# A change to a kernel

A Trainium2 kernel in raw Bass. Each change is traced through the code before it is run; then its result is given, and at the end why.

## The inputs

From the reference program:

~~~python
kernel_name = 'mk_gnn_preln_d4_gnn_r16_d4c8c2'
~~~

The reference program's inputs, by name, type and shape:

~~~text
x: float32 [6250, 128]
src: int32 [100000]
dst: int32 [100000]
L0_gnn_W: float32 [128, 128]
L0_gnn_attn_l: float32 [2, 64]
L0_gnn_attn_r: float32 [2, 64]
L0_gnn_bias: float32 [128]
L0_gnn_gamma: float32 [128]
L0_gnn_beta: float32 [128]
L1_gnn_W1: float32 [128, 256]
L1_gnn_att_src1: float32 [4, 64]
L1_gnn_att_dst1: float32 [4, 64]
L1_gnn_bias1: float32 [256]
L1_gnn_W2: float32 [256, 128]
L1_gnn_att_src2: float32 [1, 128]
L1_gnn_att_dst2: float32 [1, 128]
L1_gnn_bias2: float32 [128]
L2_gnn_W1l: float32 [128, 128]
L2_gnn_b1l: float32 [128]
L2_gnn_W1r: float32 [128, 128]
L2_gnn_W2l: float32 [128, 128]
L2_gnn_b2l: float32 [128]
L2_gnn_W2r: float32 [128, 128]
L3_gnn_Wq_w: float32 [128, 256]
L3_gnn_Wq_b: float32 [256]
L3_gnn_Wk_w: float32 [128, 256]
L3_gnn_Wk_b: float32 [256]
L3_gnn_Wo_w: float32 [1280, 128]
L3_gnn_Wo_b: float32 [128]
~~~

## The kernel

This version passes the check below. Parts that the changes do not touch are left out, as marked.

~~~python
import numpy as np
import concourse.bass as bass
from concourse import mybir
F32 = mybir.dt.float32
BF16 = mybir.dt.bfloat16
I32 = mybir.dt.int32
U32 = mybir.dt.uint32
I16 = mybir.dt.int16
ALU = mybir.AluOpType
ACT = mybir.ActivationFunctionType
AX = mybir.AxisListType.X
ds = bass.ds
P = 128
N = 6250
E = 100000
D = 128
NBLK = -(-N // P)
NPAD = NBLK * P
TAIL_NODES = N - (NBLK - 1) * P
ROWT = 7
ROWE = ROWT * P
# ... lines 22 to 28 stand in the diff
HALF = RING // 2
CHUNK = 16
NCHUNK = NT // CHUNK
GCOLS = 392
NEG = -1.0e38
# ... lines 34 to 40 stand in the diff
        self.sem = nc.alloc_semaphore(name)
        self.past = 0
    def ended(self, n):
        self.past += n
class Carve:
    def __init__(self, ap):
        self.ap = ap
        self.at = 0
    def take(self, shape, dt=F32):
        n = int(np.prod(shape))
        words = n if dt in (F32, I32, U32) else -(-n // 2)
        words += words % 2
        v = self.ap[:, self.at:self.at + words]
        self.at += words
        assert self.at <= self.ap.shape[1], (self.at, self.ap.shape)
        if dt != F32:
            v = v.bitcast(dt)
        v = v[:, 0:n]
        if len(shape) == 2:
            v = v.rearrange("p (a b) -> p a b", b=shape[1])
        elif len(shape) == 3:
            v = v.rearrange("p (a b c) -> p a b c", b=shape[1], c=shape[2])
        return v
class Mem:
    pass
def allocate(nc):
    m = Mem()
    def sb(name, free, dt=F32):
        return nc.alloc_sbuf_tensor(name, [P, free], dt)[:, :]
# ... lines 70 to 72 left out
    m.dst_f = sb("dst_f", NT)
# ... lines 74 to 78 left out
    m.ident_b = sb("ident_b", P, BF16)
    m.ones = sb("ones", P)
    m.zero = sb("zero", 512, BF16)
    m.mask = sb("mask", NBLK)
# ... lines 83 to 89 stand in the diff
    m.seg_start = sb("seg_start", ROWE)
    m.seg_inside = sb("seg_inside", ROWE)
    m.head_keep = sb("head_keep", ROWE)
# ... lines 93 to 100 stand in the diff
    m.agg = nc.alloc_psum_tensor("agg", [P, 2, 512], F32)[:, :, :]
    m.pa = nc.alloc_psum_tensor("pa", [P, 512], F32)[:, :]
    m.pb = nc.alloc_psum_tensor("pb", [P, 512], F32)[:, :]
    m.kv = nc.alloc_psum_tensor("kv", [P, 512], F32)[:, :]
    m.vs = nc.alloc_psum_tensor("vs", [P, 512], F32)[:, :]
    m.gathered = [Signal(nc, f"gathered{i}") for i in range(RING)]
    m.rows_ready = Signal(nc, "rows_ready")
    m.rows_free = Signal(nc, "rows_free")
    m.onehot_ready = Signal(nc, "onehot_ready")
    m.onehot_free = Signal(nc, "onehot_free")
    m.agg_done = Signal(nc, "agg_done")
    m.agg_free = Signal(nc, "agg_free")
    m.vec_to_pe = Signal(nc, "vec_to_pe")
# ... lines 114 to 116 left out
    m.stored = Signal(nc, "stored")
    m.loaded = Signal(nc, "loaded")
    m.idx_copied = Signal(nc, "idx_copied")
    m.vec_to_store = Signal(nc, "vec_to_store")
# ... lines 121 to 131 left out
    m.qk_loaded = Signal(nc, "qk_loaded")
    m.qk_used = Signal(nc, "qk_used")
    m.moved = Signal(nc, "moved")
    m.sums_read = Signal(nc, "sums_read")
# ... lines 136 to 143 stand in the diff
def flat(ap):
    return ap.rearrange("p a b -> p (a b)")
def split3(v, src, hi, mid, lo, rest):
    v.tensor_copy(hi, src)
    v.drain()
    v.tensor_tensor(rest, src, hi, ALU.subtract)
    v.drain()
    v.tensor_copy(mid, rest)
    v.drain()
    v.tensor_tensor(lo, rest, mid, ALU.subtract)
    v.drain()
def setup(nc, m, src, dst):
# ... lines 156 to 177 left out
    off = c2.take([64])
    ptr = c2.take([NBLK])
    zero_f = c2.take([1024])
    R = ROWS
    def rows(line, a, n, lead=0):
# ... lines 183 to 185 left out
    with nc.Block() as block:
        @block.sync
        def _(sp):
# ... lines 189 to 199 left out
            for H in (2, 4, 1):
                flat_line = m.inj_line[H].rearrange("(a b) c -> a (b c)", a=112)
                width = flat_line.shape[1]
# ... lines 203 to 227 left out
        def _(v):
# ... lines 229 to 254 left out
            for n, (what, to) in enumerate(((src_f, m.src_idx), (hi_f, m.src_hi), (dst_r, m.dst_f))):
                for k in range(ROWT):
                    ps = (m.pa, m.pb)[(n * ROWT + k) % 2]
# ... lines 258 to 286 left out
            v.drain().then_inc(m.vec_to_pe.sem, 1)
            v.wait_ge(m.agg_done.sem, 2)
            v.tensor_copy(tot, m.pb[:, 64:64 + NBLK])
            v.memset(off, 0.0)
            v.drain()
# ... lines 292 to 302 stand in the diff
            v.drain()
            v.tensor_tensor(tot, tot, ptr, ALU.add)
# ... lines 305 to 310 left out
        def _(pe):
            pe.wait_ge(m.pool_to_vec.sem, 1)
            for n, what in enumerate((src_f, hi_f, dst_r)):
                for k in range(ROWT):
                    ps = (m.pa, m.pb)[(n * ROWT + k) % 2]
# ... lines 316 to 323 left out
            with pe.Fori(0, NT // 16) as j:
                for half in range(2):
                    pe.wait_ge(m.onehot_ready.sem, 2 * j + half + 1)
                    for i in range(half * 8, half * 8 + 8):
                        last = pe.matmul(m.pa[:, 0:NBLK], lo_hot[:, i, :], hi_hot[:, i, :], start=False, stop=True,
                                         skip_group_check=True)
                    last.then_inc(m.onehot_free.sem, 1)
            pe.matmul(m.pa[:, 0:1], m.zero[:, 0:P], m.zero[:, 0:1], start=False, stop=True,
                      skip_group_check=True).then_inc(m.agg_done.sem, 1)
# ... lines 333 to 345 left out
class NodeSteps:
    def __init__(self, b, sig, per_block):
        self.b, self.sig, self.per, self.n = b, sig, per_block, 0
    def give(self, ins):
        ins.then_inc(self.sig.sem, 1)
        self.n += 1
    def wait(self, eng):
        self.n += 1
        eng.wait_ge(self.sig.sem, self.sig.past + self.b * self.per + self.n)
def vec_layer_norm(v, x, out, stat, to_act, from_act, extra=None):
    v.bn_stats(stat[:, 0:6], x)
    v.drain()
    v.bn_aggr(stat[:, 6:8], stat[:, 0:6])
    v.drain()
    v.tensor_scalar(stat[:, 8:9], stat[:, 7:8], EPS, None, ALU.add)
    to_act.give(v.drain())
    from_act.wait(v)
    v.reciprocal(stat[:, 10:11], stat[:, 9:10])
    v.drain()
    v.tensor_scalar(out, x, stat[:, 6:7], stat[:, 10:11], ALU.subtract, ALU.mult)
    v.drain()
def act_layer_norm(a, stat, to_vec, from_vec):
    from_vec.wait(a)
    to_vec.give(a.activation(stat[:, 9:10], stat[:, 8:9], ACT.Sqrt))
class Layout:
# ... lines 371 to 389 stand in the diff
            self.ks = c.take([257])
# ... lines 391 to 397 left out
            self.wk = c.take([256])
# ... lines 399 to 421 stand in the diff
    elif i == 1:
        W.take([264]); w2x = W.take([2, 130]); bias = W.take([256])
    elif i == 2:
# ... lines 425 to 437 stand in the diff
            sp.sem_inc(m.rows_ready.sem, RING)
            with sp.Fori(0, NT // RING) as j:
                for s in range(RING):
                    sp.wait_ge(m.gathered[s].sem, m.gathered[s].past + j * 16 + 16)
                    sp.sem_inc(m.rows_ready.sem, 1)
# ... lines 443 to 458 left out
        def _(v):
            if layer3:
# ... lines 461 to 463 left out
                v.tensor_copy(L.vss[0:1, :, 0:128], m.vs[0:1, 0:256].rearrange("p (a b) -> p a b", b=128))
# ... lines 465 to 556 stand in the diff
                    to_pe.give(v.drain())
# ... lines 558 to 603 stand in the diff
                        to_pe.give(v.drain())
                        from_pe.wait(v)
# ... lines 606 to 618 left out
                        for h in range(2):
                            v.tensor_scalar(L.qn[:, h * D:(h + 1) * D], L.qk[:, h * D:(h + 1) * D], L.rd[:, h:h + 1],
                                            None, ALU.mult)
                            v.tensor_scalar(L.ks[:, h * D:(h + 1) * D], L.qk[:, 256 + h * D:256 + (h + 1) * D],
                                            L.rd[:, 2 + h:3 + h], None, ALU.mult)
                        v.tensor_copy(L.ks[:, 256:257], m.mask[:, ds(b, 1)])
# ... lines 625 to 665 stand in the diff
                to_vec = NodeSteps(b, m.act_to_vec, n_va)
                from_vec = NodeSteps(b, m.vec_to_act, n_va)
                if with_self:
                    s.wait_ge(m.self_used.sem, m.self_used.past + b + 1)
                    s.dma_start(L.self_rows[:, 0:width], m.table[i][ds(b * P, P), :]).then_inc(m.self_loaded.sem, 16)
                if layer3:
                    s.wait_ge(m.qk_used.sem, m.qk_used.past + b + 1)
                    s.dma_start(flat(L.qt), m.q_line[ds(b * P, P), :]).then_inc(m.qk_loaded.sem, 16)
                    s.dma_start(L.ks, m.k_line[ds(b * P, P), :]).then_inc(m.qk_loaded.sem, 16)
                for _n in range({0: 2, 2: 1, 4: 1}.get(i, 0)):
                    act_layer_norm(s, L.stat, to_vec, from_vec)
                if i == 4:
                    from_vec.wait(s)
# ... lines 679 to 686 stand in the diff
                if i == 4:
                    s.dma_start(m.q_line[ds(b * P, P), :], flat(L.qt)).then_inc(m.qk_used.sem, 16)
                    s.dma_start(m.k_line[ds(b * P, P), :], L.ks).then_inc(m.qk_used.sem, 16)
            if i == 4:
                s.wait_ge(m.qk_used.sem, m.qk_used.past + NBLK * 32 + 1)
            if i == 8:
                s.dma_start(out[0:(NBLK - 1) * P, :].rearrange("(b p) d -> p b d", p=P)[TAIL_NODES:P],
                            m.x[TAIL_NODES:P, 0:NBLK - 1, :]).then_inc(m.stored.sem, 16)
                s.wait_ge(m.stored.sem, m.stored.past + NBLK * 16 + 16)
            else:
                s.wait_ge(m.stored.sem, m.stored.past + NBLK * 16)
        @block.tensor
# ... lines 699 to 705 stand in the diff
                pe.sem_inc(m.qk_used.sem, 1)
            if layer3:
                pe.wait_ge(m.sums_read.sem, m.sums_read.past + 1)
# ... lines 709 to 755 stand in the diff
                    from_vec.wait(pe)
                    to_vec.give(pe.matmul(m.pb[:, 0:264], L.ht[:, 0, :], w_x, start=True, stop=True))
                elif i == 1:
                    from_vec.wait(pe)
# ... lines 760 to 764 left out
                elif i in (3, 4):
# ... lines 766 to 771 left out
                    if i == 4:
                        from_vec.wait(pe)
                        to_vec.give(pe.transpose(m.pa[:, 0:P], L.hs, m.ident))
                        from_vec.wait(pe)
                        pe.matmul(m.pb[:, 0:256], L.ht[:, 0, :], L.wq, start=True, stop=True)
                        pe.matmul(m.pb[:, 256:512], L.ht[:, 0, :], L.wk, start=True, stop=True)
# ... lines 778 to 788 stand in the diff
                    pe.wait_ge(m.qk_loaded.sem, m.qk_loaded.past + b * 32 + 32)
                    for h in range(2):
                        pe.matmul(m.pb[:, h * 129:(h + 1) * 129], L.qt[:, h, :], L.kvs[:, h, :], start=True, stop=False)
                        last = pe.matmul(m.pb[:, h * 129:(h + 1) * 129], m.ones[0:1, 0:P], L.vss[0:1, h, :],
                                         start=False, stop=True)
                    to_vec.give(last)
                    from_vec.wait(pe)
# ... lines 796 to 821 stand in the diff
    m.act_to_vec.ended(NBLK * n_va)
    m.vec_to_store.ended(NBLK)
# ... lines 824 to 830 stand in the diff
        m.qk_loaded.ended(32 * NBLK)
# ... lines 832 to 834 left out
def edge_weights(nc, m, i):
    H = (2, 4, 1)[i]
    with_self = i > 0
    c = Carve(m.shared)
    el = c.take([NT, H])
# ... lines 840 to 845 left out
    tab = c.take([3 * H, NBLK], BF16)
    tab_rest = c.take([H, NBLK])
    c.at = tail_at
# ... lines 849 to 853 left out
    last = c.take([8])
# ... lines 855 to 858 left out
    node_t = c.take([NBLK, H])
# ... lines 860 to 871 stand in the diff
    max_line, inj_line = m.max_line[H], m.inj_line[H]
    G = NBLK // 7
    with nc.Block() as block:
# ... lines 875 to 924 left out
        def _(v):
# ... lines 926 to 958 left out
            to_pe = [2 + n]
            from_pe = [n]
# ... lines 961 to 1011 left out
            v.drain().then_inc(m.vec_to_pool.sem, 1)
# ... lines 1013 to 1026 stand in the diff
            v.drain()
# ... lines 1028 to 1039 left out
            v.wait_ge(m.act_to_vec.sem, m.act_to_vec.past + (2 if with_self else 1))
            give_pe()
# ... lines 1042 to 1057 stand in the diff
            n = 0
            if with_self:
                s.wait_ge(m.vec_to_act.sem, m.vec_to_act.past + 1)
                s.activation(node_t, node_t, ACT.Exp).then_inc(m.act_to_vec.sem, 1)
# ... lines 1062 to 1065 left out
        def _(pe):
# ... lines 1067 to 1070 left out
            with pe.Fori(0, NCHUNK) as q:
                pe.wait_ge(m.lo_onehot.sem, m.lo_onehot.past + q + 1)
                for u in range(units):
                    ps = (m.pa, m.pb)[u % 2]
# ... lines 1075 to 1123 left out
def line(ap):
# ... lines 1125 to 1131 stand in the diff
    sd = c.take([NBLK])
    rstd = c.take([NBLK])
    w_x = c.take([132])
    att = c.take([2, D])
# ... lines 1136 to 1142 stand in the diff
        def _(sp):
            load = m.loaded.sem
            sp.wait_ge(m.vec_to_store.sem, m.vec_to_store.past + 1)
# ... lines 1146 to 1152 left out
            sp.wait_ge(m.vec_to_store.sem, m.vec_to_store.past + 2)
            sp.dma_start(m.table[0].rearrange("(b p) w -> p b w", p=P), tab).then_inc(m.stored.sem, 16)
            sp.wait_ge(m.stored.sem, m.stored.past + 16)
        @block.vector
        def _(v):
# ... lines 1158 to 1166 stand in the diff
            v.tensor_reduce(w_x[:, D:D + 4], prod.rearrange("p j (h c) -> p (j h) c", c=64), AX, ALU.add)
# ... lines 1168 to 1184 left out
            v.drain().then_inc(m.vec_to_act.sem, 1)
# ... lines 1186 to 1195 stand in the diff
        def _(s):
# ... lines 1197 to 1224 left out
def prepare(nc, m, i, a):
    L = Layout(m, i)
    W = L.wt
    tmp = Carve(m.shared)
    tmp.at = NBLK * D
# ... lines 1230 to 1317 left out
~~~

## The check

Each version is built for the chip and then run in the instruction-level simulator with its race detector on. The run must end, and the outputs must be finite and agree with the reference within bounds. A version can fail by a data race, a semaphore race, a deadlock, NaN or inf, wrong values, a read of memory that it has not written, or a refusal by the build. The simulator fills memory that was never written with NaN and refuses most reads of bytes that still belong to an earlier tile.

## Change 1, to the kernel above

~~~diff
--- before.py
+++ after.py
@@ -22,7 +22,7 @@
 ROWS = -(-E // ROWE)
 NT = ROWS * ROWT
 EPAD = NT * P
-LAST_TILE = E // P
+LAST_GROUP = E // (2 * P)
 FULL_ROWS = E // ROWE
 TAIL = E - FULL_ROWS * ROWE
 RING = 16
@@ -34,7 +34,6 @@
 EPS = 1e-5
 SLOPE = 0.2
 BIG_INDEX = 1 << 20
-OH_MATS = 48
 assert NT % RING == 0 and NT % CHUNK == 0 and E % P == 32 and GCOLS == 8 * NBLK
 class Signal:
     def __init__(self, nc, name):
@@ -83,7 +82,7 @@
     m.deg = sb("deg", NBLK)
     m.deg_inv = sb("deg_inv", NBLK)
     m.has = sb("has", NBLK)
-    m.first_tile = sb("first_tile", 64, I32)
+    m.first_group = sb("first_group", 64, I32)
     m.idx_stage = sb("idx_stage", RING, U32)
     m.start_idx = sb("start_idx", NBLK, U32)
     m.last_idx = sb("last_idx", NBLK, U32)
@@ -93,8 +92,8 @@
     m.row_neg = sb("row_neg", P)
     m.row_inside = sb("row_inside", P)
     m.alpha = sb("alpha", NBLK * 8)
-    m.w_self = sb("w_self", NBLK * 12)
-    m.edge_w = sb("edge_w", NT * 12)
+    m.w_self = sb("w_self", NBLK * 4)
+    m.edge_w = sb("edge_w", 4800)
     m.weights = sb("weights", 3200)
     m.post = sb("post", 2340)
     m.shared = sb("shared", 15600)
@@ -136,8 +135,8 @@
     m.lo_line = nc.dram_tensor("lo_line", [1, EPAD], BF16).ap()
     m.max_line = {H: nc.dram_tensor(f"max_line{H}_{k}", [EPAD, H], F32).ap() for k, H in enumerate((2, 4, 1))}
     m.inj_line = {H: nc.dram_tensor(f"inj_line{H}_{k}", [EPAD, 2 * H], F32).ap() for k, H in enumerate((2, 4, 1))}
-    widths = [390, 780, 387, 384, 384, 384, 768, 768, 768]
-    m.table = [nc.dram_tensor(f"table{i}", [NPAD, w], BF16).ap() for i, w in enumerate(widths)]
+    widths = [130, 260, 129, 128, 128, 128, 256, 256, 256]
+    m.table = [nc.dram_tensor(f"table{i}", [NPAD, w], F32).ap() for i, w in enumerate(widths)]
     m.q_line = nc.dram_tensor("q_line", [NBLK * P, 256], F32).ap()
     m.k_line = nc.dram_tensor("k_line", [NBLK * P, 257], F32).ap()
     return m
@@ -292,11 +291,11 @@
             v.tensor_tensor_scan(off[:, 1:NBLK + 1], m.ones[:, 0:NBLK], tot, 0.0, ALU.mult, ALU.add)
             v.drain()
             v.tensor_tensor(ptr, m.pb[:, 0:NBLK], off[:, 0:NBLK], ALU.add)
-            v.tensor_copy(m.first_tile, off)
+            v.tensor_copy(m.first_group, off)
             v.tensor_scalar(m.has, m.deg, 0.0, None, ALU.is_gt)
             v.tensor_scalar(m.deg_inv, m.deg, 1.0, None, ALU.max)
             v.drain()
-            v.tensor_scalar(m.first_tile, m.first_tile, 7, None, ALU.logical_shift_right)
+            v.tensor_scalar(m.first_group, m.first_group, 8, None, ALU.logical_shift_right)
             v.reciprocal(m.deg_inv, m.deg_inv)
             v.tensor_scalar(tot, m.has, -float(BIG_INDEX), float(BIG_INDEX), ALU.mult, ALU.add)
             v.tensor_tensor(off[:, 0:NBLK], ptr, m.deg, ALU.add)
@@ -371,19 +370,19 @@
     def __init__(self, m, i):
         c = Carve(m.shared)
         self.acc = c.take([NBLK, D])
-        self.rows_base = c.take([RING * 780], BF16)
-        self.oh = c.take([OH_MATS * P], BF16)
+        self.rows_base = c.take([RING * 260])
+        self.oh = c.take([2, P])
+        self.msg = c.take([2, 260])
         c = Carve(m.post)
         self.stat = c.take([16])
-        self.nd = c.take({0: [2, 65], 1: [4, 65]}.get(i, [1, 129]))
+        self.own = c.take([4, 65] if i == 1 else [1, 129])
         self.rd = c.take([4])
         self.o = c.take([256])
         self.hs = c.take([D])
-        self.rest = c.take([264])
         self.t = c.take([2, 129])
         self.ht = c.take([2, P])
-        self.tb = c.take([780], BF16)
-        self.self_rows = c.take([780], BF16)
+        self.tb = c.take([260])
+        self.self_rows = c.take([260])
         self.wt = Carve(m.weights)
         c = Carve(m.edge_w)
         if i >= 4:
@@ -399,23 +398,24 @@
             self.bqk = c.take([512])
             self.wo = c.take([10, D])
             self.bo = c.take([D])
-PARTS = [(0, 195), (0, 130), (0, 65)]
+def key_sums(pe, m, L):
+    for h in range(2):
+        pe.matmul(m.kv[:, h * 129:(h + 1) * 129], L.ks[:, h * D:(h + 1) * D], L.t[:, h, :],
+                  start=False, stop=True, skip_group_check=True)
+        pe.matmul(m.vs[0:1, h * D:(h + 1) * D], L.ks[:, 256:257], L.t[:, h, 0:D],
+                  start=False, stop=True, skip_group_check=True)
 def edge_pass(nc, m, i, a, out):
     heads = (2, 4, 1, 0, 0, 0, 0, 0, 0)[i]
     width = m.table[i].shape[1]
-    mats = max(1, 3 * heads)
-    slots = {1: 16, 3: 16, 6: 8, 12: 4}[mats]
+    cols = 129 if i == 2 else 65
+    weigh_rows = i in (0, 1)
     with_self = i in (1, 2)
+    layer3 = i >= 5
     L = Layout(m, i)
     rows = L.rows_base[:, 0:RING * width]
-    oh = L.oh
-    halves = [(0, 390), (1, 390)] if i == 1 else [(0, width)] if width <= 390 else [(0, 384), (1, 384)]
-    layer3 = i >= 5
-    c65 = 129 if i == 2 else 65
     n_va = (2, 0, 1, 0, 2, 0, 0, 0, 0)[i]
     n_vp = {0: 2, 1: 2, 2: 0, 3: 2, 4: 5, 5: 2, 6: 2, 7: 2, 8: 2}[i]
     n_pv = {0: 2, 1: 2, 2: 0, 3: 2, 4: 5, 5: 3, 6: 3, 7: 3, 8: 3}[i]
-    stores_out = i == 8
     W = L.wt
     if i == 0:
         w_x = W.take([264]); bias = W.take([D]); gamma = W.take([D]); beta = W.take([D])
@@ -425,13 +425,11 @@
         bias = W.take([D])
     elif i in (3, 4):
         w_l = W.take([D]); w_r = W.take([D]); bias = W.take([D])
-    if with_self:
-        W.take([1024 - W.at]) if W.at < 1024 else None
-        self_oh = W.take([12 * P], BF16)
-    def mat(slot_it, j):
-        return oh[:, ds((slot_it % slots) * (mats * P) + j * P, P)]
-    def row(slot, a0, n):
-        return rows[:, ds(slot * width + a0, n)]
+    def groups(eng, b):
+        return (eng.value_load(m.first_group[0:1, ds(b, 1)], min_val=0, max_val=LAST_GROUP),
+                eng.value_load(m.first_group[0:1, ds(b + 1, 1)], min_val=0, max_val=LAST_GROUP))
+    def row(t):
+        return rows[:, ds((t % RING) * width, width)]
     with nc.Block() as block:
         @block.sync
         def _(sp):
@@ -465,92 +463,96 @@
                 v.drain().then_inc(m.sums_read.sem, 1)
             if i in (0, 1):
                 nh, nc_ = ((4, 65), (1, 129))[i]
-                tbv = L.tb[:, 0:nh * 3 * nc_].rearrange("p (h k c) -> p h k c", k=3, c=nc_)
-                v.memset(tbv[:, :, :, nc_ - 1:nc_], 0.0)
-                v.drain()
-                v.memset(tbv[:, :, 0, nc_ - 1:nc_], 1.0)
+                tbv = L.tb[:, 0:nh * nc_].rearrange("p (h c) -> p h c", c=nc_)
+                v.memset(tbv[:, :, nc_ - 1:nc_], 1.0)
             if i in (4, 5, 6, 7):
                 v.memset(L.t[:, :, 128:129], 1.0)
             v.drain()
-            with v.Fori(0, NBLK) as b:
-                f0 = v.value_load(m.first_tile[0:1, ds(b, 1)], min_val=0, max_val=LAST_TILE)
-                f1 = v.value_load(m.first_tile[0:1, ds(b + 1, 1)], min_val=0, max_val=LAST_TILE)
+            def hot(b, g, s):
+                t = 2 * g + s
                 node = m.iota_n[:, ds(b * P, P)]
+                v.wait_ge(m.onehot_free.sem, m.onehot_free.past + 2 * (g + b) + s + 1)
+                if weigh_rows:
+                    v.tensor_scalar(L.oh[:, s, :], node, m.dst_f[:, ds(t, 1)], None, ALU.is_equal)
+                    v.wait_ge(m.rows_ready.sem, m.rows_ready.past + RING + t + 1)
+                    v.tensor_tensor(L.msg[:, s, 0:width].rearrange("p (h c) -> p h c", c=cols),
+                                    row(t).rearrange("p (h c) -> p h c", c=cols),
+                                    m.edge_w[:, ds(t * heads, heads)].unsqueeze(2).to_broadcast([P, heads, cols]),
+                                    ALU.mult).then_inc(m.onehot_ready.sem, 1)
+                elif heads:
+                    v.tensor_scalar(L.oh[:, s, :], node, m.dst_f[:, ds(t, 1)], m.edge_w[:, ds(t, 1)],
+                                    ALU.is_equal, ALU.mult).then_inc(m.onehot_ready.sem, 1)
+                else:
+                    v.tensor_scalar(L.oh[:, s, :], node, m.dst_f[:, ds(t, 1)], None,
+                                    ALU.is_equal).then_inc(m.onehot_ready.sem, 1)
+            def one_hots(b):
+                g0, g1 = groups(v, b)
+                with v.If(g1 > g0):
+                    with v.Fori(g0, g1) as g:
+                        hot(b, g, 0)
+                        hot(b, g, 1)
+                v.nop()
+                hot(b, g1, 0)
+                hot(b, g1, 1)
+            def node_part(b):
                 to_act = NodeSteps(b, m.vec_to_act, n_va)
                 from_act = NodeSteps(b, m.act_to_vec, n_va)
                 to_pe = NodeSteps(b, m.vec_to_pe, n_vp)
                 from_pe = NodeSteps(b, m.pe_to_vec, n_pv)
+                xb = flat(m.x[:, ds(b, 1), :])
+                hb = flat(m.h[:, ds(b, 1), :])
+                accb = flat(L.acc[:, ds(b, 1), :])
+                agg = flat(m.agg[:, ds(b % 2, 1), 0:width])
+                o = L.o[:, 0:D]
+                def next_norm(to):
+                    vec_layer_norm(v, xb, to, L.stat, to_act, from_act)
+                    v.tensor_scalar(to, to, 0.0, None, ALU.max)
+                    v.drain()
+                def staged_free():
+                    v.wait_ge(m.stored.sem, m.stored.past + b * 16)
                 if with_self:
-                    v.wait_ge(m.self_used.sem, m.self_used.past + b + 1)
-                    for j in range(mats):
-                        v.tensor_scalar(self_oh[:, j * P:(j + 1) * P], m.ident_b,
-                                        m.w_self[:, ds(b * mats + j, 1)], None, ALU.mult)
-                    v.drain().then_inc(m.self_ready.sem, 1)
-                def hot(t):
-                    v.wait_ge(m.onehot_free.sem, m.onehot_free.past + t + b + 1)
-                    for j in range(mats):
-                        last = v.tensor_scalar(mat(t + b, j), node, m.dst_f[:, ds(t, 1)],
-                                               m.edge_w[:, ds(t * mats + j, 1)] if heads else None,
-                                               ALU.is_equal, *([ALU.mult] if heads else []))
-                    last.then_inc(m.onehot_ready.sem, 1)
-                with v.If(f1 > f0):
-                    with v.Fori(f0, f1) as t:
-                        hot(t)
-                v.nop()
-                hot(f1)
+                    v.wait_ge(m.self_loaded.sem, m.self_loaded.past + b * 16 + 16)
+                    v.tensor_tensor(L.own, L.self_rows[:, 0:width].rearrange("p (h c) -> p h c", c=cols),
+                                    m.w_self[:, ds(b * heads, heads)].unsqueeze(2).to_broadcast([P, heads, cols]),
+                                    ALU.mult)
+                    v.drain().then_inc(m.self_used.sem, 1)
                 v.wait_ge(m.agg_done.sem, m.agg_done.past + b + 1)
                 if heads:
-                    hb = min(heads, 2)
-                    for bank, n in halves:
-                        v.tensor_reduce(L.nd[:, bank * 2:bank * 2 + hb, :],
-                                        m.agg[:, bank, 0:n].rearrange("p (h k c) -> p h c k", k=3, c=c65), AX, ALU.add)
-                else:
-                    for bank, n in halves:
-                        v.tensor_reduce(L.o[:, bank * D:bank * D + D],
-                                        m.agg[:, bank, 0:n].rearrange("p (k c) -> p c k", k=3), AX, ALU.add)
-                v.drain().then_inc(m.agg_free.sem, 1)
-                if heads:
-                    w = c65 - 1
-                    v.tensor_scalar(L.rd[:, 0:heads], L.nd[:, :, w], 0.5, None, ALU.max)
+                    w = cols - 1
+                    sums = agg.rearrange("p (h c) -> p h c", c=cols)
+                    if with_self:
+                        v.tensor_tensor(L.own, sums, L.own, ALU.add)
+                        v.drain().then_inc(m.agg_free.sem, 1)
+                        sums = L.own
+                    v.tensor_scalar(L.rd[:, 0:heads], sums[:, :, w], 0.5, None, ALU.max)
                     v.drain()
                     v.reciprocal(L.rd[:, 0:heads], L.rd[:, 0:heads])
                     v.drain()
                     for h in range(heads):
-                        v.tensor_scalar(L.o[:, h * w:(h + 1) * w], L.nd[:, h, 0:w], L.rd[:, h:h + 1], None, ALU.mult)
+                        v.scalar_tensor_tensor(L.o[:, h * w:(h + 1) * w], sums[:, h, 0:w], L.rd[:, h:h + 1],
+                                               bias[:, h * w:(h + 1) * w], ALU.mult, ALU.add)
+                    if with_self:
+                        v.drain()
+                    else:
+                        v.drain().then_inc(m.agg_free.sem, 1)
+                if i == 0:
+                    vec_layer_norm(v, o, o, L.stat, to_act, from_act)
+                    v.tensor_tensor(o, o, gamma, ALU.mult)
+                    v.tensor_tensor(L.hs, xb, beta, ALU.add)
                     v.drain()
-                    v.tensor_tensor(L.o[:, 0:heads * w], L.o[:, 0:heads * w], bias, ALU.add)
+                    v.tensor_tensor(xb, L.hs, o, ALU.add)
                     v.drain()
-                xb = flat(m.x[:, ds(b, 1), :])
-                hb_ = flat(m.h[:, ds(b, 1), :])
-                accb = flat(L.acc[:, ds(b, 1), :])
-                def next_norm():
-                    vec_layer_norm(v, xb, L.hs, L.stat, to_act, from_act)
-                    v.tensor_scalar(L.hs, L.hs, 0.0, None, ALU.max)
-                    v.drain()
-                def table_free():
-                    v.wait_ge(m.stored.sem, m.stored.past + b * 16)
-                def alphas(at, n):
-                    v.tensor_copy(m.alpha[:, ds(b * 2 * n, 2 * n)], m.pb[:, at:at + 2 * n])
-                if i == 0:
-                    vec_layer_norm(v, L.o[:, 0:D], L.o[:, 0:D], L.stat, to_act, from_act)
-                    v.tensor_tensor(L.o[:, 0:D], L.o[:, 0:D], gamma, ALU.mult)
-                    v.drain()
-                    v.tensor_tensor(L.o[:, 0:D], L.o[:, 0:D], beta, ALU.add)
-                    v.drain()
-                    v.tensor_tensor(xb, xb, L.o[:, 0:D], ALU.add)
-                    v.drain()
-                    next_norm()
-                    v.tensor_copy(hb_, L.hs)
+                    next_norm(L.hs)
+                    v.tensor_copy(hb, L.hs)
                     to_pe.give(v.drain())
                     from_pe.wait(v)
                     v.tensor_copy(L.ht[:, 0, :], m.pa[:, 0:P])
                     to_pe.give(v.drain())
-                    table_free()
+                    staged_free()
                     from_pe.wait(v)
-                    alphas(256, 4)
-                    tbv = L.tb.rearrange("p (h k c) -> p h k c", k=3, c=65)
-                    split3(v, m.pb[:, 0:256].rearrange("p (h c) -> p h c", c=64), tbv[:, :, 0, 0:64], tbv[:, :, 1, 0:64],
-                           tbv[:, :, 2, 0:64], L.rest[:, 0:256].rearrange("p (h c) -> p h c", c=64))
+                    v.tensor_copy(m.alpha[:, ds(b * 8, 8)], m.pb[:, 256:264])
+                    v.tensor_copy(L.tb[:, 0:260].rearrange("p (h c) -> p h c", c=65)[:, :, 0:64],
+                                  m.pb[:, 0:256].rearrange("p (h c) -> p h c", c=64))
                     v.drain().then_inc(m.vec_to_store.sem, 1)
                 elif i == 1:
                     v.scalar_tensor_tensor(L.o, L.o, SLOPE, L.o, ALU.mult, ALU.max)
@@ -558,46 +560,40 @@
                     from_pe.wait(v)
                     v.tensor_copy(flat(L.ht), m.pa[:, 0:256])
                     to_pe.give(v.drain())
-                    table_free()
+                    staged_free()
                     from_pe.wait(v)
-                    alphas(128, 1)
-                    tbv = L.tb[:, 0:387].rearrange("p (k c) -> p k c", c=129)
-                    split3(v, m.pb[:, 0:128], tbv[:, 0, 0:128], tbv[:, 1, 0:128], tbv[:, 2, 0:128], L.rest[:, 0:128])
+                    v.tensor_copy(m.alpha[:, ds(b * 2, 2)], m.pb[:, 128:130])
+                    v.tensor_copy(L.tb[:, 0:128], m.pb[:, 0:128])
                     v.drain().then_inc(m.vec_to_store.sem, 1)
                 elif i == 2:
-                    o = L.o[:, 0:D]
                     v.scalar_tensor_tensor(o, o, SLOPE, o, ALU.mult, ALU.max)
+                    v.tensor_tensor(L.hs, xb, hb, ALU.add)
                     v.drain()
-                    v.tensor_tensor(o, o, hb_, ALU.add)
+                    v.tensor_tensor(xb, L.hs, o, ALU.add)
                     v.drain()
-                    v.tensor_tensor(xb, xb, o, ALU.add)
-                    v.drain()
-                    next_norm()
-                    v.tensor_copy(hb_, L.hs)
-                    table_free()
-                    split3(v, L.hs, L.tb[:, 0:128], L.tb[:, 128:256], L.tb[:, 256:384], L.rest[:, 0:128])
+                    next_norm(hb)
                     v.drain().then_inc(m.vec_to_store.sem, 1)
                 elif i in (3, 4):
-                    own = hb_ if i == 3 else accb
-                    v.tensor_scalar(L.o[:, 0:D], L.o[:, 0:D], m.deg_inv[:, ds(b, 1)], None, ALU.mult)
-                    v.tensor_copy(L.hs, own)
+                    v.tensor_scalar(o, agg, m.deg_inv[:, ds(b, 1)], None, ALU.mult)
+                    v.tensor_copy(L.hs, hb if i == 3 else accb)
                     to_pe.give(v.drain())
                     from_pe.wait(v)
                     v.tensor_copy(flat(L.ht), m.pa[:, 0:256])
+                    v.drain().then_inc(m.agg_free.sem, 1)
                     to_pe.give(v.drain())
                     from_pe.wait(v)
-                    v.tensor_tensor(L.o[:, 0:D], m.pb[:, 0:D], bias, ALU.add)
+                    v.tensor_tensor(o, m.pb[:, 0:D], bias, ALU.add)
                     v.drain()
                     if i == 3:
-                        v.tensor_scalar(L.hs, L.o[:, 0:D], 0.0, None, ALU.max)
+                        v.tensor_scalar(accb, o, 0.0, None, ALU.max)
+                        v.drain().then_inc(m.vec_to_store.sem, 1)
+                    else:
+                        v.tensor_tensor(xb, xb, o, ALU.add)
                         v.drain()
-                        v.tensor_copy(accb, L.hs)
-                    else:
-                        v.tensor_tensor(xb, xb, L.o[:, 0:D], ALU.add)
-                        v.drain()
-                        next_norm()
+                        next_norm(L.hs)
                         for h in range(2):
                             v.tensor_copy(L.t[:, h, 0:D], L.hs)
+                        v.tensor_copy(hb, L.hs)
                         to_pe.give(v.drain())
                         from_pe.wait(v)
                         v.tensor_copy(L.ht[:, 0, :], m.pa[:, 0:P])
@@ -625,41 +621,39 @@
                         to_pe.give(v.drain())
                         from_pe.wait(v)
                         v.tensor_copy(flat(L.qt), m.pa[:, 0:256])
-                        v.drain()
-                    table_free()
-                    split3(v, L.hs, L.tb[:, 0:128], L.tb[:, 128:256], L.tb[:, 256:384], L.rest[:, 0:128])
-                    v.drain().then_inc(m.vec_to_store.sem, 1)
+                        v.drain().then_inc(m.vec_to_store.sem, 1)
                 else:
                     nb = 1 if i == 5 else 2
-                    v.tensor_scalar(L.o[:, 0:nb * D], L.o[:, 0:nb * D], m.deg_inv[:, ds(b, 1)], 0.5, ALU.mult, ALU.mult)
+                    v.tensor_scalar(L.o[:, 0:nb * D], agg, m.deg_inv[:, ds(b, 1)], 0.5, ALU.mult, ALU.mult)
+                    v.drain().then_inc(m.agg_free.sem, 1)
                     from_pe.wait(v)
                     nd = m.pb[:, 0:258].rearrange("p (h c) -> p h c", c=129)
                     v.reciprocal(L.rd[:, 0:2], nd[:, :, 128])
+                    if i < 8:
+                        staged_free()
                     v.drain()
                     for h in range(2):
                         prop = L.o[:, (h % nb) * D:(h % nb) * D + D]
                         v.scalar_tensor_tensor(L.t[:, h, 0:D], nd[:, h, 0:D], L.rd[:, h:h + 1], prop, ALU.mult, ALU.add)
                     to_pe.give(v.drain())
+                    if i < 8:
+                        v.drain().then_inc(m.vec_to_store.sem, 1)
                     from_pe.wait(v)
                     v.tensor_copy(flat(L.ht), m.pa[:, 0:256])
                     to_pe.give(v.drain())
-                    if i < 8:
-                        table_free()
-                        tbv = L.tb[:, 0:768].rearrange("p (h k c) -> p h k c", k=3, c=D)
-                        split3(v, L.t[:, :, 0:D], tbv[:, :, 0, :], tbv[:, :, 1, :], tbv[:, :, 2, :],
-                               L.rest[:, 0:256].rearrange("p (h c) -> p h c", c=D))
-                        v.drain().then_inc(m.vec_to_store.sem, 1)
-                        from_pe.wait(v)
-                        v.tensor_tensor(accb, accb, m.pb[:, 0:D], ALU.add)
-                        v.drain()
-                    else:
-                        from_pe.wait(v)
-                        v.tensor_tensor(L.hs, accb, m.pb[:, 0:D], ALU.add)
-                        v.drain()
-                        v.tensor_tensor(L.hs, L.hs, L.bo, ALU.add)
+                    from_pe.wait(v)
+                    v.tensor_tensor(accb, accb, m.pb[:, 0:D], ALU.add)
+                    v.drain()
+                    if i == 8:
+                        v.tensor_tensor(L.hs, accb, L.bo, ALU.add)
                         v.drain()
                         v.scalar_tensor_tensor(xb, L.hs, 0.5, xb, ALU.mult, ALU.add)
                         v.drain().then_inc(m.vec_to_store.sem, 1)
+            one_hots(0)
+            with v.Fori(1, NBLK) as b:
+                one_hots(b)
+                node_part(b - 1)
+            node_part(NBLK - 1)
         @block.scalar
         def _(s):
             with s.Fori(0, NBLK) as b:
@@ -679,8 +673,16 @@
                     to_vec.give(s.activation(L.stat[:, 12:16], L.rd, ACT.Sqrt))
                 s.wait_ge(m.vec_to_store.sem, m.vec_to_store.past + b + 1)
                 if i < 8:
-                    s.dma_start(m.table[i + 1][ds(b * P, P), :],
-                                L.tb[:, 0:m.table[i + 1].shape[1]]).then_inc(m.stored.sem, 16)
+                    if i < 2:
+                        of = L.tb[:, 0:m.table[i + 1].shape[1]]
+                    elif i in (2, 4):
+                        of = flat(m.h[:, ds(b, 1), :])
+                    elif i == 3:
+                        of = flat(L.acc[:, ds(b, 1), :])
+                    else:
+                        of = L.t[:, :, 0:D]
+                    to = m.table[i + 1][ds(b * P, P), :]
+                    s.dma_start(to.rearrange("p (h c) -> p h c", c=D) if i > 4 else to, of).then_inc(m.stored.sem, 16)
                 else:
                     s.dma_start(out[ds(b * P, TAIL_NODES), :],
                                 flat(m.x[0:TAIL_NODES, ds(b, 1), :])).then_inc(m.stored.sem, 16)
@@ -699,7 +701,8 @@
         def _(pe):
             if i == 0:
                 pe.sem_inc(m.rows_free.sem, RING)
-            pe.sem_inc(m.onehot_free.sem, slots)
+            pe.sem_inc(m.onehot_free.sem, 2)
+            pe.sem_inc(m.agg_free.sem, 2)
             if with_self:
                 pe.sem_inc(m.self_used.sem, 1)
             if i >= 4:
@@ -709,47 +712,29 @@
             if 4 <= i < 8:
                 pe.matmul(m.kv[:, 0:258], m.zero[:, 0:P], m.zero[:, 0:258], start=True, stop=True)
                 pe.matmul(m.vs[:, 0:256], m.zero[:, 0:P], m.zero[:, 0:256], start=True, stop=True)
-            def accumulate(mats_of, row_of):
-                if heads:
-                    for h in range(heads):
-                        for k in range(3):
-                            n = (3 - k) * c65
-                            at = (h % 2) * 3 * c65
-                            last = pe.matmul(m.agg[:, h // 2, at:at + n], mats_of(3 * h + k), row_of(h * 3 * c65, n),
-                                             start=False, stop=True, skip_group_check=True)
-                else:
-                    for bank, n in halves:
-                        last = pe.matmul(m.agg[:, bank, 0:n], mats_of(0), row_of(bank * 384, n),
-                                         start=False, stop=True, skip_group_check=True)
-                return last
-            def fence():
-                return pe.matmul(m.agg[:, 0, 0:1], m.zero[:, 0:P], m.zero[:, 0:1], start=False, stop=True,
-                                 skip_group_check=True)
-            with pe.Fori(0, NBLK) as b:
-                f0 = pe.value_load(m.first_tile[0:1, ds(b, 1)], min_val=0, max_val=LAST_TILE)
-                f1 = pe.value_load(m.first_tile[0:1, ds(b + 1, 1)], min_val=0, max_val=LAST_TILE)
+            def sums(b):
+                g0, g1 = groups(pe, b)
+                bank = flat(m.agg[:, ds(b % 2, 1), 0:width])
+                pe.wait_ge(m.agg_free.sem, m.agg_free.past + b + 1)
+                pe.matmul(bank, m.zero[:, 0:P], m.zero[:, 0:width], start=True, stop=True)
+                def group(g):
+                    for s in range(2):
+                        t = 2 * g + s
+                        if not weigh_rows:
+                            pe.wait_ge(m.rows_ready.sem, m.rows_ready.past + RING + t + 1)
+                        pe.wait_ge(m.onehot_ready.sem, m.onehot_ready.past + 2 * (g + b) + s + 1)
+                        pe.matmul(bank, L.oh[:, s, :], L.msg[:, s, 0:width] if weigh_rows else row(t),
+                                  start=False, stop=True, skip_group_check=True).then_inc(m.onehot_free.sem, 1)
+                    return pe.matmul(bank[:, 0:1], m.zero[:, 0:P], m.zero[:, 0:1], start=False, stop=True,
+                                     skip_group_check=True)
+                with pe.If(g1 > g0):
+                    with pe.Fori(g0, g1) as g:
+                        group(g).then_inc(m.rows_free.sem, 2)
+                pe.nop()
+                group(g1).then_inc(m.agg_done.sem, 1)
+            def node_part(b):
                 to_vec = NodeSteps(b, m.pe_to_vec, n_pv)
                 from_vec = NodeSteps(b, m.vec_to_pe, n_vp)
-                pe.wait_ge(m.agg_free.sem, m.agg_free.past + b)
-                for bank, n in halves:
-                    pe.matmul(m.agg[:, bank, 0:n], m.zero[:, 0:P], m.zero[:, 0:n], start=True, stop=True)
-                if with_self:
-                    pe.wait_ge(m.self_ready.sem, m.self_ready.past + b + 1)
-                    pe.wait_ge(m.self_loaded.sem, m.self_loaded.past + b * 16 + 16)
-                    accumulate(lambda j: self_oh[:, j * P:(j + 1) * P], lambda at, n: L.self_rows[:, at:at + n])
-                    fence().then_inc(m.self_used.sem, 1)
-                def tile(t):
-                    pe.wait_ge(m.rows_ready.sem, m.rows_ready.past + RING + t + 1)
-                    pe.wait_ge(m.onehot_ready.sem, m.onehot_ready.past + t + b + 1)
-                    accumulate(lambda j: mat(t + b, j), lambda at, n: row(t % RING, at, n)
-                               ).then_inc(m.onehot_free.sem, 1)
-                with pe.If(f1 > f0):
-                    with pe.Fori(f0, f1) as t:
-                        tile(t)
-                        fence().then_inc(m.rows_free.sem, 1)
-                pe.nop()
-                tile(f1)
-                fence().then_inc(m.agg_done.sem, 1)
                 if i == 0:
                     from_vec.wait(pe)
                     to_vec.give(pe.transpose(m.pa[:, 0:P], L.hs, m.ident))
@@ -778,11 +763,7 @@
                         pe.matmul(m.pa[:, 256:384], L.ht[:, 0, :], L.wo[:, 0, :], start=True, stop=False)
                         to_vec.give(pe.matmul(m.pa[:, 256:384], L.ht[:, 0, :], L.wo[:, 5, :], start=False, stop=True))
                         from_vec.wait(pe)
-                        for h in range(2):
-                            pe.matmul(m.kv[:, h * 129:(h + 1) * 129], L.ks[:, h * D:(h + 1) * D], L.t[:, h, :],
-                                      start=False, stop=True, skip_group_check=True)
-                            pe.matmul(m.vs[0:1, h * D:(h + 1) * D], L.ks[:, 256:257], L.t[:, h, 0:D],
-                                      start=False, stop=True, skip_group_check=True)
+                        key_sums(pe, m, L)
                         pe.transpose(m.pa[:, 0:P], L.qn[:, 0:P], m.ident)
                         to_vec.give(pe.transpose(m.pa[:, P:2 * P], L.qn[:, P:2 * P], m.ident))
                 elif layer3:
@@ -796,26 +777,27 @@
                     pe.transpose(m.pa[:, 0:P], L.t[:, 0, 0:D], m.ident)
                     to_vec.give(pe.transpose(m.pa[:, P:2 * P], L.t[:, 1, 0:D], m.ident))
                     if i < 8:
-                        for h in range(2):
-                            pe.matmul(m.kv[:, h * 129:(h + 1) * 129], L.ks[:, h * D:(h + 1) * D], L.t[:, h, :],
-                                      start=False, stop=True, skip_group_check=True)
-                            pe.matmul(m.vs[0:1, h * D:(h + 1) * D], L.ks[:, 256:257], L.t[:, h, 0:D],
-                                      start=False, stop=True, skip_group_check=True)
+                        key_sums(pe, m, L)
                     from_vec.wait(pe)
                     pe.matmul(m.pb[:, 0:D], L.ht[:, 0, :], L.wo[:, i - 4, :], start=True, stop=False)
                     to_vec.give(pe.matmul(m.pb[:, 0:D], L.ht[:, 1, :], L.wo[:, i + 1, :], start=False, stop=True))
                     pe.matmul(m.kv[:, 400:401], m.zero[:, 0:P], m.zero[:, 0:1], start=False, stop=True,
                               skip_group_check=True).then_inc(m.qk_used.sem, 1)
-            pe.drain().then_inc(m.rows_free.sem, NT - LAST_TILE)
+            sums(0)
+            with pe.Fori(1, NBLK) as b:
+                sums(b)
+                node_part(b - 1)
+            node_part(NBLK - 1)
+            pe.drain().then_inc(m.rows_free.sem, NT - 2 * LAST_GROUP)
     for s in m.gathered:
         s.ended(NT // RING * 16)
     m.rows_ready.ended(NT + RING)
     m.rows_free.ended(NT)
     m.idx_copied.ended(NT // HALF)
-    m.onehot_ready.ended(NBLK + LAST_TILE)
-    m.onehot_free.ended(NBLK + LAST_TILE + slots)
+    m.onehot_ready.ended(2 * (NBLK + LAST_GROUP))
+    m.onehot_free.ended(2 * (NBLK + LAST_GROUP) + 2)
     m.agg_done.ended(NBLK)
-    m.agg_free.ended(NBLK)
+    m.agg_free.ended(NBLK + 2)
     m.vec_to_pe.ended(NBLK * n_vp)
     m.pe_to_vec.ended(NBLK * n_pv)
     m.vec_to_act.ended(NBLK * n_va)
@@ -824,7 +806,6 @@
     m.stored.ended(16 * NBLK)
     if with_self:
         m.self_used.ended(NBLK + 1)
-        m.self_ready.ended(NBLK)
         m.self_loaded.ended(16 * NBLK)
     if layer3:
         m.qk_used.ended(NBLK + 1)
@@ -860,12 +841,9 @@
     neg_deg = c.take([NBLK])
     stage_idx = c.take([8], U32)
     stage_val = c.take([7, 2 * H])
-    w_b = c.take([NBLK * H], BF16)
-    c = Carve(m.weights)
-    part = c.take([NT * H], BF16)
     alpha = m.alpha[:, 0:NBLK * 2 * H].rearrange("p (b j) -> p b j", j=2 * H)
-    w_self = m.w_self[:, 0:NBLK * 3 * H].rearrange("p (b h k) -> p b h k", h=H, k=3)
-    edge_w = m.edge_w[:, 0:NT * 3 * H].rearrange("p (t h k) -> p t h k", h=H, k=3)
+    w_self = m.w_self[:, 0:NBLK * H].rearrange("p (b h) -> p b h", h=H)
+    edge_w = m.edge_w[:, 0:NT * H].rearrange("p (t h) -> p t h", h=H)
     unit = 8 // H
     units = CHUNK // unit
     R = ROWS
@@ -1013,14 +991,7 @@
             if with_self:
                 v.drain().then_inc(m.vec_to_act.sem, 1)
                 v.wait_ge(m.act_to_vec.sem, m.act_to_vec.past + 1)
-                wb = w_b.rearrange("p (b h) -> p b h", h=H)
-                for k in range(3):
-                    v.tensor_copy(wb, node_t)
-                    v.drain()
-                    v.tensor_copy(w_self[:, :, :, k], wb)
-                    if k < 2:
-                        v.tensor_tensor(node_t, node_t, wb, ALU.subtract)
-                    v.drain()
+                v.tensor_copy(w_self, node_t)
             v.wait_ge(m.loaded.sem, m.loaded.past + 16)
             for j in range(2 * H):
                 v.tensor_tensor(inj[0:R, :, j], inj[0:R, :, j], m.seg_start[0:R, :], ALU.mult)
@@ -1042,16 +1013,8 @@
             for h in range(H):
                 for k in range(ROWT):
                     wait_pe()
-                    v.tensor_copy(el[:, k:NT:ROWT, h], (m.pa, m.pb)[(from_pe[0] + 1) % 2][:, 0:R])
+                    v.tensor_copy(edge_w[:, k:NT:ROWT, h], (m.pa, m.pb)[(from_pe[0] + 1) % 2][:, 0:R])
                     give_pe()
-            elf = el.rearrange("p a b -> p (a b)")
-            for k in range(3):
-                v.tensor_copy(part, elf)
-                v.drain()
-                v.tensor_copy(edge_w[:, :, :, k], part.rearrange("p (a b) -> p a b", b=H))
-                if k < 2:
-                    v.tensor_tensor(elf, elf, part, ALU.subtract)
-                v.drain()
             v.drain()
         @block.scalar
         def _(s):
@@ -1125,7 +1088,7 @@
     return ap.rearrange("(o d) -> o d", o=1)
 def table_init(nc, m, a):
     c = Carve(m.shared)
-    tab = c.take([NBLK, 390], BF16)
+    tab = c.take([NBLK, 130])
     stats = c.take([6])
     mv_b = c.take([2])
     mv = c.take([NBLK, 2])
@@ -1136,7 +1099,6 @@
     prod = c.take([2, D])
     stage = c.take([D])
     ht = c.take([P])
-    rest = c.take([2, 64])
     whole = N // P
     with nc.Block() as block:
         @block.sync
@@ -1158,9 +1120,7 @@
             v.memset(m.x[:, whole, :], 0.0)
             v.drain().then_inc(m.vec_to_store.sem, 1)
             tv = tab.rearrange("p b (g c) -> p b g c", c=65)
-            v.memset(tv[:, :, :, 64:65], 0.0)
-            v.drain()
-            v.memset(tv[:, :, 0:6:3, 64:65], 1.0)
+            v.memset(tv[:, :, :, 64:65], 1.0)
             v.wait_ge(m.loaded.sem, m.loaded.past + 96)
             v.tensor_tensor(prod, att, w_x[:, 0:D].unsqueeze(1).to_broadcast([P, 2, D]), ALU.mult)
             v.drain()
@@ -1186,10 +1146,9 @@
             with v.Fori(0, NBLK) as b:
                 v.wait_ge(m.pe_to_vec.sem, m.pe_to_vec.past + b + 1)
                 ps = flat(m.agg[:, ds(b % 2, 1), :])
-                t1 = flat(tab[:, ds(b, 1), :]).rearrange("p (h k c) -> p h k c", k=3, c=65)
+                t1 = flat(tab[:, ds(b, 1), :]).rearrange("p (h c) -> p h c", c=65)
                 v.tensor_copy(m.alpha[:, ds(b * 4, 4)], ps[:, D:D + 4])
-                split3(v, ps[:, 0:D].rearrange("p (h c) -> p h c", c=64), t1[:, :, 0, 0:64], t1[:, :, 1, 0:64],
-                       t1[:, :, 2, 0:64], rest)
+                v.tensor_copy(t1[:, :, 0:64], ps[:, 0:D].rearrange("p (h c) -> p h c", c=64))
                 v.drain().then_inc(m.agg_free.sem, 1)
             v.drain().then_inc(m.vec_to_store.sem, 1)
         @block.scalar
~~~

### Trace

1. The diff in order.
 - `LAST_TILE` (781) becomes `LAST_GROUP` = 100000 // 256 = 390, and `OH_MATS` goes.
 - `first_group` replaces `first_tile`. `w_self` shrinks to 196 columns and `edge_w` to 4800. The tables become F32, a third as wide, and the shift is 8.
 - `Layout` gets `oh` [2,128], `msg` [2,260], `own` and F32 `tb` and `self_rows`.
 - `key_sums`, `groups`, `row(t)` and `hot(b, g, s)` are new. Vector work splits into `one_hots` and `node_part`, skewed by one block.
 - `agg` alternates banks by `b % 2`. `agg_free` gets 2 initial credits, `onehot_free` 2. `self_used` is now incremented by Vector, and `self_ready` goes from `edge_pass`.
 - Scalar stores come from `tb`, `m.h`, `acc` or `L.t`.
 - TensorE splits into `sums` and `node_part`, with the same skew.
 - `edge_weights` drops the three-way split of `w_self` and `edge_w`, and `table_init` that of `tab`.

2. Group range. ROWS = 112, NT = 784, NBLK = 49. Edge 99999 is in tile 781, group 390. Block b runs groups g0..g1, and block b+1 restarts at g1. The loops release 2 × 390 = 780 rows and the final drain adds 784 − 780 = 4. That equals `rows_free.ended(NT)`.

3. One-hot ring. Group g of block b has index n = 2(g+b)+s. The first trip (b=0, g=0) waits for 1 and 2, covered by `pe.sem_inc(m.onehot_free.sem, 2)`. Next, n=2 waits for 3, which is matmul 0 having finished with slot 0. A middle trip, b=20, g=160, s=1, has n=361 and waits for 362, so matmul 359, the previous user of slot 1, is done. The last has g+b = 390+48 = 438, n = 877, for 878 matmuls in all; `ended(2*(NBLK+LAST_GROUP)+2)` gives 880. Counts agree.

4. Can a row be overwritten while Vector multiplies it into `msg`? Vector waits `RING + t + 1` and its product increments `onehot_ready`. TensorE waits for that before the group's fence increments `rows_free` by 2. The release therefore follows Vector's read.

5. Agg banks. Block 0 waits `agg_free` 1 and block 1 waits 2, both initial credits. Block 2 waits 3, which is Vector having read block 0. Block 48 waits 49 = 2 + 47, so block 46 has been read. Total is 51, matching `ended(NBLK + 2)`. Vector reads bank b%2 while TensorE fills the other. TensorE's initial increment precedes Vector's through `agg_done`.

6. Does the skew deadlock? Vector runs `one_hots(b+1)` then `node_part(b)`; TensorE runs `sums(b+1)` then `node_part(b)`. `sums(b+1)` needs the read of block b−1, which Vector did before `one_hots(b+1)`. The circle does not form.

7. Self rows. TensorE gives one credit. Vector's `self_used` increment follows `self_loaded`, which follows that credit. Total is 50, as `ended(NBLK + 1)` says. The in-place `own` addition has one PSUM and one SBUF input, which the engine may take.

8. Space and initialisation. Shared: 6272 + 4160 + 256 + 520 = 11208 of 15600 columns. Post for i=1 needs 16+260+4+256+128+258+256+260+260 = 1698 of 2340. `edge_w` for four heads needs 3136 of 4800; the takes of `Layout` on `edge_w` are partly left out, so that total cannot be formed. The ones columns of `tb` are set before the loop, and the later copies write 0:64 or 0:128 only.

9. Stored sources. For i=2 the source is `m.h` of block b, which no later block writes. For i=5..7 it is `L.t`, rewritten after `staged_free()` sees `stored` at b*16, so the earlier store is complete.

10. PSUM scratch `pb` under the skew, i = 5..7. TensorE's `node_part(b)` begins with `pe.wait_ge(m.qk_loaded.sem, ... b * 32 + 32)` and then writes `m.pb[:, h * 129:(h + 1) * 129]`, with no `from_vec.wait` before it. Vector's last read for the previous block is `v.tensor_tensor(accb, accb, m.pb[:, 0:D], ALU.add)`, after which it gives TensorE nothing directly. What orders that read before the next write?

11. Middle trip, b=20. TensorE runs `sums(21)` before `node_part(20)`, and `sums(21)` waits for `onehot_ready` of block 21. Vector makes those one-hots after `node_part(19)`, including its `pb` read and `v.drain()`. The read of block 19 precedes the write of block 20. In the loop the edge exists.

12. Last trips. The loop's last trip is b=48: Vector runs `one_hots(48)`, `node_part(47)`; TensorE runs `sums(48)`, `node_part(47)`. Then both go straight to `node_part(NBLK - 1)` = `node_part(48)`. No `sums(49)` stands between. The last one-hot TensorE waited for was made before Vector's `node_part(47)`, so it says nothing about the `pb` read in that part.

13. Could another path supply the edge? TensorE's wait is `qk_loaded` at 48*32+32. Scalar issues those loads after `qk_used` reaches 49: 1 initial plus 48 increments from TensorE's own `kv` fence, the last of them issued after the block-47 `pb` matmul and not waiting for Vector's read. Scalar has also passed `vec_to_store` 48 in trip 47. For i < 8 that increment stands right after `to_pe.give(v.drain())` for `L.t`, before the second and third `from_pe.wait` and before the `pb` read. So it does not cover the read. `agg_free` is not waited on again, and the first `from_vec.wait` of block 48 comes after the `pb` matmuls.

14. So in passes 5, 6 and 7, Vector's read of `pb[:, 0:128]` for block 47 and TensorE's write of `pb[:, 0:129]` for block 48 touch the same bytes with no ordering. The DMA latency usually separates them in time, but a latency is not a wait. The Trainium skill's PSUM page also calls for a semaphore guard by bank and quadrant whenever TensorE writes while Vector reads. In pass 8 `vec_to_store` follows the read, so that pass is closed. The earlier code ran one-hots of block b after Vector's whole block b−1, which gave this edge for every block.

15. Other passes. For i = 0 and 1, TensorE's part starts with `from_vec.wait`, which follows Vector's earlier block. For i = 3 and 4 the opening lines are left out. Pass 2 has no TensorE node part.

16. Weighing. Counts, space and values hold where printed, and no hang shows. The missing edge at the final block of pass 5 is structural, present on every schedule, and should be reported as a race on `pb`. The remaining doubt is whether the detector reports a pair that is separated in time by a DMA round trip.

Verdict before the run: it fails with a data race (chance of passing: 20 in 100).

### Result

The version failed with a data race.

~~~text
PsumBankConflict: PSUM bank conflict (core 0): PE WRITE(pb) and the earlier DVE READ(pb) both use PSUM bank 3, partitions 0-31, and nothing orders them: the earlier instruction is DVE instruction #14286 and engine PE is only synchronized with DVE instructions through #14285.
Prior Instruction I-7564 : DVE TensorTensor out=[dt.float32@shared_set:R[DVE_tmp_7569][[15600, 128], [1, 128]]] in=[dt.float32@shared_set:R[DVE_tmp_7569][[15600, 128], [1, 128]], dt.float32@pb_set:[[512, 128], [1, 128]]] op=AluOpType.add 
Current Instruction I-7912 :  PE Matmult wait:S[qk_loaded]>=1568 out=[dt.float32@pb_set:[[512, 128], [1, 129]]] in=[dt.float32@edge_w_set+1794:[[4800, 128], [1, 129]], dt.float32@edge_w_set+514:[[4800, 128], [1, 128]]] start_tensor_calc=True stop_tensor_calc=False tile_size=(128, 128) tile_position=(0, 0) 
~~~

## Trying a fix

Steps 12 to 14 found this. 1568 is 48*32+32, so I-7912 opens block 48 of pass 5; DVE #14286 is block 47's `accb` addition reading `pb`. The changed `vec_to_store` increment precedes that read; placing it after makes Scalar's next loads carry the edge.

~~~diff
--- before.py
+++ after.py
@@ -637,6 +637,4 @@
                         v.scalar_tensor_tensor(L.t[:, h, 0:D], nd[:, h, 0:D], L.rd[:, h:h + 1], prop, ALU.mult, ALU.add)
                     to_pe.give(v.drain())
-                    if i < 8:
-                        v.drain().then_inc(m.vec_to_store.sem, 1)
                     from_pe.wait(v)
                     v.tensor_copy(flat(L.ht), m.pa[:, 0:256])
@@ -644,6 +642,8 @@
                     from_pe.wait(v)
                     v.tensor_tensor(accb, accb, m.pb[:, 0:D], ALU.add)
-                    v.drain()
-                    if i == 8:
+                    if i < 8:
+                        v.drain().then_inc(m.vec_to_store.sem, 1)
+                    else:
+                        v.drain()
                         v.tensor_tensor(L.hs, accb, L.bo, ALU.add)
                         v.drain()
~~~

Scalar waits for `vec_to_store` 48 before issuing block 48's loads, and TensorE waits for those loads, so the `pb` read is covered in passes 5 to 7 exactly as in pass 8. The count stays 49 per pass. Block 47's Vector part needs nothing from TensorE's block 48, so no circle forms. A fault in a later pass, hidden so far, is the remaining risk. Chance of passing: 87 in 100.

The patched version passed the check.

The run confirms that the `pb` report is gone and no other fault shows; the patched version was not run on a chip. The patch cures the fault with a true edge through Scalar's loads. It gives up an overlap: in passes 5 to 7 the store of `L.t` now waits for the output product and the `accb` addition. Passes 6 and 7 share the moved line, and the printed code shows no other place to mend.

## Why change 1 failed

The rule comes from the PSUM page of the Trainium skill: TensorE and Vector accesses to one bank and quadrant need a semaphore edge. Before the change, TensorE waited in every block for one-hots that Vector made after its whole previous block, so the read was always covered.

On a chip the hazard is real, since the PSUM page says colliding accesses raise an error and may return wrong data. A DMA round trip of about 2 µs stands between the two, so whether they would meet is unclear (not run).

The trace in hindsight. Steps 12 and 13 decided it, and both hold: no `sums(49)` stands between the last two node parts, and neither `qk_used` nor `vec_to_store` covers the read. Recounted: 784 − 780 = 4, 878 one-hot matmuls, 51 `agg_free` increments, 11208 and 1698 columns.

The result settles the doubt in step 16: the detector reports a missing edge despite the DMA round trip. Step 14's "latency usually separates them in time" was a guess about timing. Step 8's `edge_w` total and step 15's view of passes 3 and 4 rest on left-out lines. Passes 6 and 7 have the same gap by the code, but the failing run stopped in pass 5; the patched version moves the increment behind the read in all three.

To carry over. When a loop is skewed so that one block's sums precede the previous block's node part, trace the peeled last call too: an edge on a shared PSUM scratch bank that came through the next block's one-hots is missing there, unless another wait gives it.
